# A change to a kernel

A Trainium2 kernel in raw Bass. Each change is traced through the code before it is run; then its result is given, and at the end why.

## The inputs

From the reference program:

~~~python
kernel_name = 'mk_adaln_d1_jaxref_r8_e50d73'
_drawn_inputs = setup_inputs
def setup_inputs(seed: int=0):
    np.random.seed(seed)
    _w = jnp.asarray
    def _L0_attn_setup():
        import jax, jax.numpy as jnp
        import numpy as np
        H, D, R, S, K, EV = (8, 32, 6, 2, 2, 2)
        HID = 256
        DV = D * EV
        KEY_DIM = H * D
        VAL_DIM = KEY_DIM * EV
        key = jax.random.key(seed)
        ks = jax.random.split(key, 9)
        b, t = (2, 128)
        def lin(k, fan_in, shape):
            return jax.random.normal(k, shape, jnp.float32) * fan_in ** (-0.5)
        return {'hidden_states': jax.random.normal(ks[0], (b, t, HID), jnp.float32), 'Wq': lin(ks[1], HID, (HID, KEY_DIM)), 'Wk': lin(ks[2], HID, (HID, KEY_DIM)), 'Wv': lin(ks[3], HID, (HID, VAL_DIM)), 'Wq_exp': lin(ks[4], D, (H, D, D * R)), 'Wk_exp': lin(ks[5], D, (H, D, D * R)), 'Wgate': lin(ks[6], D, (D, R - S)), 'Wg': lin(ks[7], HID, (HID, VAL_DIM)), 'Wo': lin(ks[8], VAL_DIM, (VAL_DIM, HID))}
    _L0_attn_in = _L0_attn_setup()
    def _L0_ffn_setup():
        import jax, jax.numpy as jnp
        import numpy as np
        def ternary_quantize(t, threshold, scale):
            return jnp.where(t > threshold, scale, jnp.where(t < -threshold, -scale, 0.0)).astype(t.dtype)
        key = jax.random.key(seed)
        k1, k2, k3 = jax.random.split(key, 3)
        B, S, D = (4, 512, 256)
        x = jax.random.normal(k1, (B, S, D), dtype=jnp.float32)
        weight = jax.random.normal(k2, (D, D), dtype=jnp.float32) * 0.02
        rram_variation = jax.random.normal(k3, (D, D), dtype=jnp.float32) * 0.05
        return {'x': x, 'weight': weight, 'rram_variation': rram_variation}
    _L0_ffn_in = _L0_ffn_setup()
    _L0_c = _w((lambda *s: np.random.randn(*s).astype(np.float32) * 0.05)(8, 256))
    _L0_wmod = _w((lambda *s: np.random.randn(*s).astype(np.float32) * 0.05)(256, 6 * 256) * 256 ** (-0.5))
    _d = {'L0_attn_hidden_states': _L0_attn_in['hidden_states'], 'L0_attn_Wq': _L0_attn_in['Wq'], 'L0_attn_Wk': _L0_attn_in['Wk'], 'L0_attn_Wv': _L0_attn_in['Wv'], 'L0_attn_Wq_exp': _L0_attn_in['Wq_exp'], 'L0_attn_Wk_exp': _L0_attn_in['Wk_exp'], 'L0_attn_Wgate': _L0_attn_in['Wgate'], 'L0_attn_Wg': _L0_attn_in['Wg'], 'L0_attn_Wo': _L0_attn_in['Wo'], 'L0_ffn_weight': _L0_ffn_in['weight'], 'L0_ffn_rram_variation': _L0_ffn_in['rram_variation'], 'L0_c': _L0_c, 'L0_wmod': _L0_wmod}
    _x0 = _d['L0_attn_hidden_states']
    _d['L0_attn_hidden_states'] = jax.random.normal(jax.random.fold_in(jax.random.key(seed), 1), (8, 512, 256), dtype=_x0.dtype)
    del _x0
    return _d
def setup_inputs(seed=0):
    import zlib
    import numpy as np
    out = dict(_drawn_inputs(seed))
    spreads = {}
    factors = {'L0_attn_Wq': 7.058,
     'L0_attn_Wk': 7.278,
     'L0_attn_Wv': 5.675,
     'L0_attn_Wq_exp': 7.311,
     'L0_attn_Wk_exp': 7.384,
     'L0_attn_Wgate': 8.0,
     'L0_attn_Wg': 5.993,
     'L0_attn_Wo': 5.659,
     'L0_ffn_rram_variation': 8.0}
    for name, (base, spread) in spreads.items():
        noise = np.random.default_rng([zlib.crc32(name.encode()), seed]).standard_normal(out[name].shape)
        drawn = base * np.exp(spread * noise) if base else spread * noise
        out[name] = jnp.asarray(drawn.astype(out[name].dtype))
    for name, factor in factors.items():
        out[name] = (out[name] * factor).astype(out[name].dtype)
    return out
~~~

## The kernel

This version passes the check below. Parts that the changes do not touch are left out, as marked.

~~~python
from contextlib import ExitStack
import numpy as np
import concourse.bass as bass
from concourse import mybir
F32 = mybir.dt.float32
F32R = mybir.dt.float32r
BF16 = mybir.dt.bfloat16
ALU = mybir.AluOpType
ACT = mybir.ActivationFunctionType
X = mybir.AxisListType.X
NB, T, HID = 8, 512, 256
H, D, R, S = 8, 32, 6, 2
NE = R - S
DV = 2 * D
P = 128
QT = T // P
KC = HID // P
VC = H * DV // P
HG = P // D
SLOTS = S + 2
SCALE = float(D) ** -0.5
BIG = 1.0e30
EPS = 1e-5
FLT_MIN = 1.17549435e-38
TH_X, SC_X, TH_W, SC_W = 0.33, 0.5, 0.2, 0.6
STEPS = 2 * QT
MIX_FROM = 3
TILES = H * STEPS
RING = 3
V1 = (H - 2) * DV
KINDS = {
# ... lines 32 to 34 left out
def kind_at(i):
    return {-1: "pre", 0: "first", NB - 1: "last", NB: "tail"}.get(i, "mid")
def mixing(w):
    return (0, w) if w >= 0 else (-1, H + w)
def beside(kind, w, j):
    scores, before, after = KINDS[kind]
# ... lines 41 to 69 left out
AUX = {k: [x for w in range(H) for j in range(STEPS) for x in beside(k, w, j)] for k in KINDS}
ON_DVE = ("g", "lg", "un", "PV", "ao", "ff")
def every(x):
    return True
def by_dve(x):
    return x[0] in ON_DVE
def by_act(x):
    return x[0] not in ON_DVE
def started(i, which):
    n = {k: sum(map(which, a)) for k, a in AUX.items()}
    if isinstance(i, int):
        return sum(n[kind_at(k)] for k in range(-1, i))
    return i * n["mid"] + (n["pre"] + n["first"] - n["mid"])
def nth(i, kind, item, which):
    if item in AUX[kind]:
        a = AUX[kind]
        return started(i, which) + sum(map(which, a[:a.index(item) + 1]))
    old = item[:-1] + (item[-1] + 1,)
    kinds = {kind_at(i - 1)} if isinstance(i, int) else {"first", "mid"}
    left = {sum(map(which, AUX[k][AUX[k].index(old) + 1:])) for k in kinds}
    assert len(left) == 1, (item, kinds)
    return started(i, which) + (-left.pop())
def bank_of(kind, item):
    return (len(AUX[kind]) - AUX[kind].index(item)) % 2
def bank_before(kind, item):
    n = AUX[kind].index(item)
    if n >= 2:
        return AUX[kind][n - 2]
    if kind == "pre":
        return None
    old = AUX["pre" if kind == "first" else "last" if kind == "tail" else "mid"]
    x = old[-1] if bank_of(kind, item) == 1 else old[-2]
    return x[:-1] + (x[-1] - 1,)
def build(nc, x, wq, wk, wv, wq_exp, wk_exp, wgate, wg, wo, ffn_w_t, ffn_r_t, c_t, wmod, ident_in, gates, out):
    ctx = ExitStack()
    with ctx:
        def sb(name, shape, dt=F32):
            return ctx.enter_context(nc.sbuf_tensor(name, shape, dt))
        def sem(name):
            return ctx.enter_context(nc.semaphore(name))
        Wq = sb("Wq", [P, KC, HID])
        Wk = sb("Wk", [P, KC, HID])
        Wv = sb("Wv", [P, KC, H * DV])
        Wg = sb("Wg", [P, KC, H * DV])
        Wo = sb("Wo", [P, VC, HID])
# ... lines 115 to 119 left out
        ident = sb("ident", [P, P])
        identb = sb("identb", [P, P], BF16)
        ones = sb("ones", [P, 1])
        ffnW = sb("ffnW", [P, KC, HID])
        cT = sb("cT", [P, KC, NB])
        siluc = sb("siluc", [P, KC, NB])
        modT = sb("modT", [P, 4 * KC, NB])
        order = sb("order", [P, 1, NE])
# ... lines 128 to 130 left out
        xn = sb("xn", [P, QT, HID])
# ... lines 132 to 142 left out
        G = QT * H
        def small(name, n=NE):
            return sb(name, [P, G, n])
# ... lines 146 to 149 left out
        RW, NM, Z = small("RW", SLOTS), small("NM", SLOTS), small("Z", SLOTS)
        RWn, NMn, Zn = small("RWn", SLOTS), small("NMn", SLOTS), small("Zn", SLOTS)
# ... lines 152 to 157 left out
        QR = sb("QR", [P, 2, 2, T])
        KR = sb("KR", [P, 2, T])
        M = sb("M", [P, 2, 3, T], BF16)
# ... lines 161 to 165 left out
        probs = sb("probs", [P, 2, QT, SLOTS, T])
        AT = sb("AT", [P, 2, QT, T])
        scores = [ctx.enter_context(nc.psum_tensor(f"scores{i}", [P, 2, T], F32)) for i in range(RING)]
        aux = [ctx.enter_context(nc.psum_tensor(f"aux{i}", [P, T], F32)) for i in range(2)]
        wmodF = probs[:, 0, 0:2, :, :].rearrange("p a b c -> p (a b c)")[:, 0:KC * 6 * HID].rearrange(
            "p (k m) -> p k m", k=KC)
        ffnL = probs[:, 1, 0, :, :].rearrange("p b c -> p (b c)")[:, 0:2 * KC * HID].rearrange(
            "p (a k m) -> p a k m", a=2, k=KC)
        ffnA = probs[:, 1, 0, :, :].rearrange("p b c -> p (b c)")[:, 2 * KC * HID:4 * KC * HID].rearrange(
            "p (a k m) -> p a k m", a=2, k=KC)
        ec = gT[:, 0, 0:KC * NB].rearrange("p (k b) -> p k b", k=KC)
        gates_row = probs[0:NB, 0, 1, 2, :].rearrange("b (g c) -> b g c", g=2)
        gates_tmp = probs[0:NB, 0, 1, 3, :].rearrange("b (g c) -> b g c", g=2)
# ... lines 179 to 185 left out
        blocks_loaded = sem("blocks_loaded")
# ... lines 187 to 189 left out
        gates_full = sem("gates_full")
        gates_ready = sem("gates_ready")
        gates_stored = sem("gates_stored")
        gate_loaded = sem("gate_loaded")
        masks_loaded = [sem("masks_loaded_even"), sem("masks_loaded_odd")]
        qk_low = sem("qk_low")
        q_masked = sem("q_masked")
        qk_packed = [sem("qk_packed_even"), sem("qk_packed_odd")]
        weights_loaded = sem("weights_loaded")
        c_exp = sem("c_exp")
        silu_ready = sem("silu_ready")
        consts_ready = sem("consts_ready")
        pro_full = sem("pro_full")
        x_for_norm = sem("x_for_norm")
# ... lines 204 to 219 left out
        bias_ready = sem("bias_ready")
# ... lines 221 to 227 left out
        dve_chain = sem("dve_chain")
        pool_chain = sem("pool_chain")
        pool_passed = sem("pool_passed")
        W_DMAS = 10
        WAIT_W = 16 * W_DMAS
        PACK = 16 * 8
        LOWS = [("q", 0), ("q", 1), ("k", 0), ("k", 1)]
        QKPACK = 16 * 4
        MASKS = 16 * 3
        block = ctx.enter_context(nc.Block())
        def aux_is_full(eng, i, kind, item):
            eng.wait_ge(aux_full, nth(i, kind, item, every))
        def taken(eng, i, kind, item):
            if by_dve(item):
                eng.wait_ge(dve_took, nth(i, kind, item, by_dve))
            else:
                eng.wait_ge(act_took, nth(i, kind, item, by_act))
        def bank(kind, item):
            return aux[bank_of(kind, item)]
        def iterations(eng, body):
            body(-1, "pre")
            body(0, "first")
            with eng.Fori(1, NB - 1) as i:
                body(i, "mid")
            body(NB - 1, "last")
            body(NB, "tail")
        @block.sync
        def _(sp):
            for src, dst in ((wq, Wq), (wk, Wk), (wv, Wv), (wg, Wg), (wo, Wo)):
                sp.dma_start(dst[:], src.rearrange("(k p) m -> p k m", p=P)).then_inc(weights_loaded, 16)
            sp.dma_start(wmodF, wmod.rearrange("(k p) m -> p k m", p=P)).then_inc(weights_loaded, 16)
            for n, src in enumerate((wq_exp, wk_exp)):
                sp.dma_start(raw[:, n], src.rearrange("h d c -> d h c")).then_inc(raw_loaded, 16)
            sp.dma_start(ffnL[:, 0], ffn_w_t.rearrange("(k p) m -> p k m", p=P)).then_inc(weights_loaded, 16)
            sp.dma_start(ffnL[:, 1], ffn_r_t.rearrange("(k p) m -> p k m", p=P)).then_inc(weights_loaded, 16)
            sp.dma_start(cT[:], c_t.rearrange("(k p) m -> p k m", p=P)).then_inc(weights_loaded, 16)
            sp.dma_start(ident[:], ident_in).then_inc(weights_loaded, 16)
            sp.wait_ge(zeroed, 3)
            for g in range(HG):
                sp.dma_start(WgateB[D * g:D * (g + 1), g, :], wgate).then_inc(blocks_loaded, 16)
            sp.wait_ge(low_split, 4)
            for n, (dst_r, dst_s) in enumerate(((WqR, WqS), (WkR, WkS))):
                for src, dst in ((splitR[:, n], dst_r[:]), (splitS[:, n, :, 0::2], dst_s[:, :, 0, :]),
                                 (splitS[:, n, :, 1::2], dst_s[:, :, 2, :])):
                    for part in range(2):
                        for r in range(2):
                            sp.dma_start(dst[2 * D * part + r:2 * D * (part + 1):2].bitcast(F32),
                                         src[:, part].bitcast(F32)).then_inc(blocks_loaded, 16)
            sp.wait_ge(gates_ready, 1)
            sp.dma_start(gates, gates_row.rearrange("b g c -> b (g c)")).then_inc(gates_stored, 16)
            sp.wait_ge(gates_stored, 16)
            def rows_of(a, i):
                return a[bass.ds(i, 1), :, :].rearrange("a (t p) c -> p (a t) c", p=P)
            def load_gate(b, which):
                sp.dma_start(gate[:], gates[bass.ds(b, 1), which * HID:(which + 1) * HID].broadcast_to((P, HID))
                             ).then_inc(gate_loaded, 16)
            def pack_qk(h):
                rows = slice(D * (h % HG), D * (h % HG + 1))
                for n, src in enumerate((qT, kT)):
                    for r in range(2):
                        sp.dma_start(qkpack[2 * D * r:2 * D * (r + 1), h % 2, n, :].bitcast(F32),
                                     src[rows, h // HG, :, :].bitcast(F32)).then_inc(qk_packed[h % 2], 16)
            def body(i, kind):
                scores_, before, after = KINDS[kind]
                if kind == "pre":
                    sp.dma_start(xn[:], rows_of(x, 0)).then_inc(x_for_norm, 16)
                for w in range(H):
                    h = (w + 1) % H
                    rel = (w + 1) // H
                    if (rel == 0 and scores_) or (rel == 1 and after):
                        a = h % 2
                        if a == 0:
                            sp.wait_ge(low_ready, (i + rel) * H + (h + 2))
                        elif w > 0 or kind != "first":
                            sp.wait_ge(scores_full, i * TILES + STEPS * w)
                        for qk, parts in ((0, (0, 0, 1, 1)), (1, (0, 1, 0, 1))):
                            for r, part in enumerate(parts):
                                sp.dma_start(
                                    pack[D * r:D * (r + 1), a, qk, :, :].bitcast(F32),
                                    stage[S * D * a:S * D * (a + 1), qk, part, :].bitcast(F32),
                                ).then_inc(packed[a], 16)
                    if w % 2 == 0:
                        rel, h = (w + 2) // H, (w + 2) % H
                        if (rel == 0 and scores_) or (rel == 1 and after):
                            if rel == 1:
                                sp.wait_ge(qk_low, (i + 1) * (2 * KC) + (1 + LOWS.index(("k", 0))))
                            else:
                                aux_is_full(sp, i, kind, ("qR", w, 0))
                            pack_qk(h)
                            if scores_:
                                aux_is_full(sp, i, kind, ("qR", w + 1, 0))
                            pack_qk(h + 1)
                    if w == 2 and before:
                        taken(sp, i, kind, ("ao", 1, -1))
                        load_gate(i - 1, 1)
                    if w == 4 and kind != "pre" and after:
                        aux_is_full(sp, i, kind, ("ff", 1, -1) if before else ("hT", KC - 1, 0))
                        sp.dma_start(xn[:], rows_of(x, i + 1)).then_inc(x_for_norm, 16)
                    if w == 5 and before:
                        sp.wait_ge(out_ready, i)
                        sp.dma_start(rows_of(out, i - 1), xh[:]).then_inc(out_stored, 16)
                    if w == 5 and scores_:
                        sp.dma_start(xs[:], rows_of(x, i)).then_inc(x_for_sum, 16)
                        load_gate(i, 0)
            iterations(sp, body)
            sp.wait_ge(out_stored, 16 * NB)
        @block.gpsimd
        def _(pool):
            for dst in (WgateB[:], WqS[:, :, 1, :].bitcast(F32), WkS[:, :, 1, :].bitcast(F32)):
                nc.gpsimd.memset(dst, 0.0).then_inc(zeroed, 1)
            nc.gpsimd.memset(halfneg[:], -0.5).then_inc(pool_chain, 1)
            pool.wait_ge(pool_chain, 1)
            def root(b, k):
                pool.wait_ge(eps_ready[k], b + 1)
                nc.gpsimd.tensor_tensor(rstd[:], veps[:], halfneg[:], ALU.pow).then_inc(rstd_ready[k], 1)
            def body(i, kind):
                scores_, before, after = KINDS[kind]
                def low_part(item, dst, high, sem_):
                    if item[0] != "q":
                        taken(pool, i, kind, item)
                    nc.gpsimd.tensor_tensor(dst, dst.bitcast(F32), high.bitcast(F32), ALU.subtract).then_inc(sem_, 1)
                def low_of_qk(name, n):
                    dst = qT if name == "q" else kT
                    low_part((name, n, 1), dst[:, n, 1, :], dst[:, n, 0, :], qk_low)
                def mix_shared(rel, h, t):
                    b = i + rel
                    for s in range(S):
                        e = probs[:, h % 2, t, s, :]
                        last = nc.gpsimd.tensor_scalar(e, e, coef[:, h % 2, t, s:s + 1], 1.0, ALU.mult, ALU.mult)
                    last.then_inc(scaled, 1)
                    pool.wait_ge(scaled, b * (H * QT) + (h * QT + t + 1))
                    nc.gpsimd.tensor_tensor(probs[:, h % 2, t, 0, :], probs[:, h % 2, t, 0, :],
                                            probs[:, h % 2, t, 1, :], ALU.add).then_inc(half_mixed, 1)
                def mask_queries(rel, h):
                    a = h % 2
                    taken(pool, i, kind, ("qR", h, rel))
                    pool.wait_ge(masks_loaded[a], (i + rel) * (MASKS * H // 2) + MASKS * (h // 2 + 1))
                    nc.gpsimd.tensor_tensor(QR[:, a, 1, :], QR[:, a, 0, :], M[:, a, 1, :], ALU.mult).then_inc(q_masked, 1)
                    pool.wait_ge(q_masked, (i + rel) * (2 * H) + (2 * h + 1))
                    nc.gpsimd.tensor_tensor(QR[:, a, 0, :], QR[:, a, 0, :], M[:, a, 0, :], ALU.mult).then_inc(q_masked, 1)
                for w in range(H):
                    nxt, rel = (w + 1) % H, (w + 1) // H
                    prepares = (rel == 0 and scores_) or (rel == 1 and after)
                    if w == 6 and after:
                        aux_is_full(pool, i, kind, ("lg", 1))
                        low_of_qk("q", 0)
                        low_of_qk("q", 1)
                        low_of_qk("k", 0)
                    if prepares and nxt % 2 == 0:
                        for n, name in enumerate(("QS", "KS")):
                            low_part((name, nxt // 2, rel), stage[:, n, 1, :], stage[:, n, 0, :], low_ready)
                    if w == 5 and after:
                        root(i + 1, 0)
                    back, h = mixing(w - 1)
                    mixes = (back == 0 and scores_) or (back == -1 and before)
                    if mixes:
                        pool.wait_ge(coef_ready, (i + back) * H + (h + 1))
                        pool.sem_inc(pool_passed, 1)
                    for t in range(QT):
                        if mixes:
                            mix_shared(back, h, t)
                        if prepares and t == (1 if w < H - 1 else 3):
                            mask_queries(rel, nxt)
                    if w == 2 and before:
                        root(i - 1, 1)
                    if w == 7 and after:
                        low_of_qk("k", 1)
            iterations(pool, body)
        @block.scalar
        def _(act):
            act.wait_ge(weights_loaded, WAIT_W)
            nc.scalar.activation(ec, cT[:], ACT.Exp, scale=-1.0).then_inc(c_exp, 1)
            act.wait_ge(consts_ready, 1)
            def body(i, kind):
                scores_, before, after = KINDS[kind]
                def take(item, dst, func=ACT.Copy, src=None, **kw):
                    aux_is_full(act, i, kind, item)
                    src = bank(kind, item)[:] if src is None else src
                    return nc.scalar.activation(dst, src, func, **kw).then_inc(act_took, 1)
                def load_masks(h):
                    for n in range(3):
                        row = 3 * NE * h + NE * n
                        nc.scalar.dma_start(
                            M[:, h % 2, n, :],
                            ohT[row:row + NE, :].rearrange("e (o t) -> e o t", o=1).broadcast_to((NE, D, T))
                        ).then_inc(masks_loaded[h % 2], 16)
                def high_and_value(item, dst):
                    aux_is_full(act, i, kind, item)
                    nc.scalar.activation(dst[:, 0, :], bank(kind, item)[:], ACT.Copy)
                    take(item, dst[:, 1, :].bitcast(F32))
                for w in range(H):
                    for j in range(STEPS):
                        for item in beside(kind, w, j):
# ... lines 421 to 425 left out
                            elif name in ("q", "k"):
                                if scores_:
                                    for a in range(2):
                                        act.wait_ge(qk_packed[a], (i + 1) * (QKPACK * H // 2))
                                high_and_value(item, (qT if name == "q" else kT)[:, n])
                            elif name == "v":
# ... lines 432 to 458 left out
                        if j == 1 and w < H - 1 and scores_:
                            if w > 0 or before:
                                act.wait_ge(scores_full, i * TILES + STEPS * w)
                            load_masks(w + 1)
                        if after and (w, j) == (6, 2):
                            taken(act, i, kind, ("lg", 1))
                            nc.scalar.activation(ls[:], ls[:], ACT.Exp).then_inc(lexp_ready, 1)
                        if scores_:
                            t, routed = j // 2, j % 2
                            m = w * STEPS + j
                            tile = scores[m % RING]
                            act.wait_ge(bias_ready, i * TILES + (m + 1))
                            if routed == 0 and (w >= 2 or before):
                                rel, h = mixing(w - 2)
# ... lines 473 to 483 left out
        @block.vector
        def _(dve):
            CHAIN = 512
            dve.wait_ge(weights_loaded, WAIT_W)
            nc.vector.tensor_copy(identb[:], ident[:])
            dve.wait_ge(raw_loaded, 32)
            def halves(n):
                return ((splitR[:, n], raw[:, n, :, S * D:R * D]),
                        (splitS[:, n].rearrange("p l h (d e) -> p l h d e", e=S),
                         raw[:, n, :, 0:S * D].rearrange("p h (e d) -> p h d e", e=S)))
# ... lines 494 to 498 left out
            for n in range(2):
                for dst, src in halves(n):
                    nc.vector.tensor_tensor(dst[:, 1], src, dst[:, 0].bitcast(F32), ALU.subtract).then_inc(low_split, 1)
            nc.vector.memset(ones[:], 1.0)
            for e in range(NE):
                nc.vector.memset(order[:, 0, e:e + 1], float(NE - e))
            for a, shared in ((Zn, BIG), (NMn, 0.0)):
                nc.vector.memset(a[:, :, 0:S], shared)
            nc.vector.tensor_scalar(ffnA[:, 0], ffnL[:, 0], TH_W, SC_W, ALU.is_gt, ALU.mult)
            nc.vector.tensor_scalar(ffnA[:, 1], ffnL[:, 0], -TH_W, SC_W, ALU.is_lt, ALU.mult).then_inc(dve_chain, 1)
            dve.wait_ge(dve_chain, 1)
            nc.vector.tensor_tensor(ffnA[:, 0], ffnA[:, 0], ffnA[:, 1], ALU.subtract).then_inc(dve_chain, 1)
            dve.wait_ge(dve_chain, 2)
            nc.vector.tensor_tensor(ffnW[:], ffnA[:, 0], ffnL[:, 1], ALU.add)
            dve.wait_ge(c_exp, 1)
            nc.vector.tensor_scalar(ec, ec, 1.0, None, ALU.add).then_inc(dve_chain, 1)
            dve.wait_ge(dve_chain, 3)
            nc.vector.reciprocal(ec, ec).then_inc(dve_chain, 1)
            dve.wait_ge(dve_chain, 4)
            nc.vector.tensor_tensor(siluc[:], ec, cT[:], ALU.mult).then_inc(silu_ready, 1)
            dve.wait_ge(pro_full, 1)
            mod_ps = aux[0][:, 0:4 * KC * NB].rearrange("p (k b) -> p k b", b=NB)
            for half in range(2):
                s0 = 2 * KC * half
                nc.vector.tensor_copy(modT[:, s0:s0 + KC], mod_ps[:, s0:s0 + KC])
                last = nc.vector.tensor_scalar(modT[:, s0 + KC:s0 + 2 * KC], mod_ps[:, s0 + KC:s0 + 2 * KC],
                                               1.0, None, ALU.add)
            last.then_inc(consts_ready, 1)
            dve.wait_ge(gates_full, 1)
            raw_gates = aux[1][0:NB, :].rearrange("b (g c) -> b g c", g=2)
            nc.vector.tensor_scalar(gates_tmp, raw_gates, 0.0, None, ALU.is_ge)
            nc.vector.tensor_scalar(gates_row, raw_gates, 0.0, None, ALU.is_lt).then_inc(dve_chain, 1)
            dve.wait_ge(dve_chain, 5)
            nc.vector.scalar_tensor_tensor(gates_tmp, raw_gates, 0.25, gates_tmp, ALU.max, ALU.mult)
            nc.vector.scalar_tensor_tensor(gates_row, raw_gates, -0.25, gates_row, ALU.min, ALU.mult).then_inc(dve_chain, 1)
            dve.wait_ge(dve_chain, 6)
            nc.vector.tensor_tensor(gates_row, gates_tmp, gates_row, ALU.add).then_inc(gates_ready, 1)
            dve.wait_ge(gates_ready, 1)
            PRO = 6
            def over_e(a):
                return a[:].rearrange("p (g o) -> p g o", o=1).broadcast_to((P, G, NE))
            def by_tile(a):
                return a.rearrange("p (t h) e -> p t h e", t=QT)
            def body(i, kind):
                scores_, before, after = KINDS[kind]
                count = [0]
                def mark(ins):
                    count[0] += 1
                    ins.then_inc(dve_chain, 1)
                    return count[0]
                def need(n):
                    dve.wait_ge(dve_chain, i * CHAIN + (PRO + CHAIN + n))
                def link(ins):
                    need(mark(ins))
                def statistics(k, rows):
                    for t in range(QT):
                        n = mark(nc.vector.bn_stats(stats[:, t, :], rows[:, t, :]))
                    need(n)
                    nc.vector.tensor_tensor(mv[:, 0], stats[:, :, 1], stats[:, :, 4], ALU.add)
                    nc.vector.tensor_tensor(mv[:, 1], stats[:, :, 1], stats[:, :, 4], ALU.subtract)
                    link(nc.vector.tensor_tensor(mv[:, 2], stats[:, :, 2], stats[:, :, 5], ALU.add))
                    nc.vector.tensor_scalar(mv[:, 0], mv[:, 0], 0.5, None, ALU.mult)
                    nc.vector.tensor_scalar(mv[:, 2], mv[:, 2], 1.0 / HID, EPS, ALU.mult, ALU.add)
                    link(nc.vector.scalar_tensor_tensor(mv[:, 1], mv[:, 1], 0.25, mv[:, 1], ALU.mult, ALU.mult))
                    nc.vector.tensor_tensor(veps[:], mv[:, 1], mv[:, 2], ALU.add).then_inc(eps_ready[k], 1)
                def normalise(b, k, rows, dst):
                    dve.wait_ge(rstd_ready[k], b + 1)
                    for t in range(QT):
                        last = nc.vector.tensor_scalar(dst[:, t, :], rows[:, t, :], mv[:, 0, t:t + 1], rstd[:, t:t + 1],
                                                       ALU.subtract, ALU.mult)
                    last.then_inc(xh_ready[k], 1)
                def first_max(src, top, dst):
                    yield link(nc.vector.tensor_reduce(top[:], src[:], X, ALU.max))
                    yield link(nc.vector.tensor_tensor(eq[:], src[:], over_e(top), ALU.is_equal))
                    yield link(nc.vector.tensor_tensor(eq[:], eq[:], order[:].broadcast_to((P, G, NE)), ALU.mult))
                    yield link(nc.vector.tensor_reduce(r1[0][:], eq[:], X, ALU.max))
                    yield link(nc.vector.tensor_tensor(dst, eq[:], over_e(r1[0]), ALU.is_equal))
                oh0 = rm[:, :, 0, :]
                oh1 = rm[:, :, 1, :]
                def route_scores(b):
                    dve.wait_ge(lexp_ready, b + 1)
                    yield link(nc.vector.tensor_reduce(r1[1][:], ls[:], X, ALU.add))
                    yield link(nc.vector.reciprocal(r1[2][:], r1[1][:]))
                    yield link(nc.vector.tensor_tensor(ls[:], ls[:], over_e(r1[2]), ALU.mult))
                    yield from first_max(ls, r1[3], oh0)
                    yield link(nc.vector.scalar_tensor_tensor(ls[:], oh0, -2.0, ls[:], ALU.mult, ALU.add))
                def route_second():
                    yield from first_max(ls, r1[4], oh1)
                    yield link(nc.vector.scalar_tensor_tensor(r1[5][:], r1[4][:], FLT_MIN, r1[4][:], ALU.is_ge, ALU.mult))
                    yield link(nc.vector.tensor_tensor(r1[6][:], r1[3][:], r1[5][:], ALU.add))
                    yield link(nc.vector.reciprocal(r1[6][:], r1[6][:]))
                    nc.vector.tensor_tensor(r1[3][:], r1[3][:], r1[6][:], ALU.mult)
                    yield link(nc.vector.tensor_tensor(r1[5][:], r1[5][:], r1[6][:], ALU.mult))
                    yield link(nc.vector.scalar_tensor_tensor(r1[7][:], r1[3][:], 1.0, r1[5][:], ALU.add, ALU.add))
                    yield link(nc.vector.reciprocal(r1[7][:], r1[7][:]))
# ... lines 594 to 606 left out
                def route_counts():
                    taken(dve, i, kind, ("un", 1))
                    masked = unmasked[:].rearrange("p (o h) e -> p o h e", o=1).broadcast_to((P, QT, H, NE))
                    for n, oh in enumerate((oh0, oh1)):
                        link(nc.vector.tensor_tensor(by_tile(eq[:]), by_tile(oh), masked, ALU.mult))
                        link(nc.vector.tensor_reduce(NMn[:, :, S + n], eq[:], X, ALU.add))
                    link(nc.vector.tensor_scalar(Zn[:, :, S:SLOTS], NMn[:, :, S:SLOTS], 0.5, BIG, ALU.is_lt, ALU.mult))
                def coefficients(b, h):
                    dve.wait_ge(ez_ready, b * H + (h + 1))
                    cf = coef[:, h % 2]
                    link(nc.vector.tensor_tensor(cf, ez[:, h % 2], by_tile(NM[:])[:, :, h, :], ALU.mult))
                    link(nc.vector.tensor_tensor(cf, cf, den[:, h % 2], ALU.add))
                    link(nc.vector.reciprocal(cf, cf))
                    nc.vector.tensor_tensor(cf, cf, by_tile(RW[:])[:, :, h, :], ALU.mult).then_inc(coef_ready, 1)
                def mix(h, t, s):
                    acc = probs[:, h % 2, t, 0, :]
                    return nc.vector.scalar_tensor_tensor(acc, probs[:, h % 2, t, s, :], coef[:, h % 2, t, s:s + 1],
                                                          acc, ALU.mult, ALU.add)
                def present(rel):
                    return scores_ if rel == 0 else before
                def gated(item, which):
                    dve.wait_ge(gate_loaded, (i - 1) * 32 + (16 * which + 16))
                    aux_is_full(dve, i, kind, item)
                    for r in range(2):
                        last = nc.vector.tensor_tensor(
                            xh[:, 2 * item[1] + r, :], bank(kind, item)[:, r * HID:(r + 1) * HID], gate[:],
                            ALU.mult)
                    last.then_inc(dve_took, 1)
                slot_in = [0]
                def mix_one(w, j):
                    for back, n in ((1, j - MIX_FROM), (2, j - MIX_FROM + STEPS)):
                        rel, h = mixing(w - back)
                        if present(rel) and 0 <= n < STEPS:
                            t = n // 2
                            if n % 2 == 0:
                                dve.wait_ge(half_mixed, (i + rel) * (H * QT) + (h * QT + t + 1))
                                slot_in[0] = mark(mix(h, t, S))
                            else:
                                if (w, j) != (0, 0):
                                    need(slot_in[0])
                                mix(h, t, S + 1).then_inc(mixed, 1)
                for w in range(H):
                    for j in range(STEPS):
# ... lines 650 to 670 left out
                        for item in beside(kind, w, j):
# ... lines 672 to 676 left out
                            elif name == "g":
                                dve.wait_ge(tanh_ready, i * VC + (n + 1))
                                nc.vector.scalar_tensor_tensor(gT[:, n, :], gT[:, n, :], 1.0, bank(kind, item)[:],
                                                               ALU.add, ALU.mult).then_inc(dve_took, 1)
                            elif name == "lg":
                                aux_is_full(dve, i, kind, item)
                                lg_ps = bank(kind, item)[:, 0:G * NE].rearrange("p (g e) -> p g e", e=NE)
                                link(nc.vector.tensor_reduce(r1[0][:], lg_ps, X, ALU.max))
                                nc.vector.tensor_tensor(ls[:], lg_ps, over_e(r1[0]), ALU.subtract).then_inc(dve_took, 1)
                            elif name == "un":
                                aux_is_full(dve, i, kind, item)
                                nc.vector.tensor_scalar(
                                    unmasked[:], bank(kind, item)[:, 0:H * NE].rearrange("p (h e) -> p h e", e=NE),
                                    -1.0, float(T), ALU.mult, ALU.add).then_inc(dve_took, 1)
                            elif name == "ao":
                                gated(item, 0)
                            elif name == "ff":
                                gated(item, 1)
                        if not scores_:
                            mix_one(w, j)
                        if before:
                            if (w, j) == (2, 6):
                                dve.wait_ge(x_for_sum, i * 16)
                                taken(dve, i, kind, ("ao", 1, -1))
# ... lines 701 to 712 left out
                            if (w, j) == (4, 0):
                                need(compared)
                                nc.vector.tensor_tensor(h2, above, h2, ALU.subtract).then_inc(xq_ready, 1)
                            if (w, j) == (4, 7):
                                taken(dve, i, kind, ("ff", 1, -1))
                                nc.vector.tensor_tensor(xh[:], xs[:], xh[:], ALU.add).then_inc(out_ready, 1)
                            if (w, j) == (7, 6):
                                dve.wait_ge(out_stored, i * 16)
                        if after:
                            if (w, j) == (5, 0):
                                dve.wait_ge(x_for_norm, i * 16 + 32)
                                statistics(0, xn)
                            if (w, j) == (5, 2):
# ... lines 726 to 747 left out
        def _(pe):
            def mm(out_, lhs, rhs, start=True, stop=True, **kw):
                return nc.tensor.matmul(out_, lhs, rhs, start=start, stop=stop, **kw)
            pe.wait_ge(silu_ready, 1)
            pe.wait_ge(weights_loaded, WAIT_W)
            for k, at in enumerate((0, 1, 3, 4)):
                for c in range(KC):
                    col = (KC * k + c) * NB
# ... lines 756 to 758 left out
            last.then_inc(pro_full, 1)
            for g, at in enumerate((2, 5)):
                for kc in range(KC):
                    last = mm(aux[1][0:NB, g * HID:(g + 1) * HID], siluc[:, kc, :],
                              wmodF[:, kc, at * HID:(at + 1) * HID], kc == 0, kc == KC - 1)
            last.then_inc(gates_full, 1)
            pe.wait_ge(gates_ready, 1)
            pe.wait_ge(blocks_loaded, 16 * (HG + 24))
            def body(i, kind):
                scores_, before, after = KINDS[kind]
                def qk_is_packed(i, h, rel):
                    pe.wait_ge(qk_packed[h % 2], (i + rel) * (QKPACK * H // 2) + QKPACK * (h // 2 + 1))
                def product(item):
                    name, n, b = item[0], item[1], i + item[-1]
# ... lines 773 to 776 left out
                    if name in ("hT", "h2T"):
                        k = int(name == "h2T")
                        pe.wait_ge(xh_ready[k], b + 1)
                        for t in range(QT):
                            last = mm(ps[:, P * t:P * (t + 1)], (xh if k else xn)[:, t, P * n:P * (n + 1)], ident[:],
# ... lines 782 to 794 left out
                                last = mm(ps[:, P * t:P * (t + 1)], hT[:, kc, P * t:P * (t + 1)], Wv[:, kc, V1:H * DV],
                                          kc == 0, kc == KC - 1)
                    elif name == "lg":
                        taken(pe, i, kind, ("q", KC - 1, 1))
                        for t in range(QT):
                            for c in range(KC):
                                col = (t * H + c * HG) * NE
                                last = mm(ps[:, col:col + HG * NE], qT[:, c, 1, P * t:P * (t + 1)].bitcast(F32),
                                          WgateB[:].rearrange("p h e -> p (h e)"))
                    elif name == "un":
                        pe.wait_ge(kmask_ready, b + 1)
                        for t in range(QT):
                            last = mm(ps[:, 0:H * NE], ones[:].broadcast_to((P, P)),
                                      kmask[:, t * H:(t + 1) * H, :].rearrange("p h e -> p (h e)"), t == 0, t == QT - 1)
                    elif name == "oT":
                        pe.wait_ge(onehot_ready, b + 1)
                        for t in range(QT):
                            last = mm(ps[0:3 * H * NE, P * t:P * (t + 1)],
# ... lines 813 to 823 left out
                    elif name == "AT":
                        t = item[2]
                        pe.wait_ge(mixed, b * (H * QT) + (n * QT + t + 1))
                        for k in range(QT):
                            last = mm(ps[:, P * k:P * (k + 1)], probs[:, n % 2, t, 0, P * k:P * (k + 1)],
# ... lines 829 to 879 left out
def kernel(**inputs):
# ... lines 881 to 891 left out
    args = [nc.dram_tensor(k, a.shape, mybir.dt.from_np(a.dtype), kind="ExternalInput").ap() for k, a in arrays.items()]
    args.append(nc.dram_tensor("gates", (NB, 2 * HID), F32, kind="Internal").ap())
    args.append(nc.dram_tensor("out", (NB, T, HID), F32, kind="ExternalOutput").ap())
# ... lines 895 to 898 left out
~~~

## The check

Each version is built for the chip and then run in the instruction-level simulator with its race detector on. The run must end, and the outputs must be finite and agree with the reference within bounds. A version can fail by a data race, a semaphore race, a deadlock, NaN or inf, wrong values, a read of memory that it has not written, or a refusal by the build. The simulator fills memory that was never written with NaN and refuses most reads of bytes that still belong to an earlier tile.

## Change 1, to the kernel above

~~~diff
--- before.py
+++ after.py
@@ -89,6 +89,10 @@
     left = {sum(map(which, AUX[k][AUX[k].index(old) + 1:])) for k in kinds}
     assert len(left) == 1, (item, kinds)
     return started(i, which) + (-left.pop())
+def latest(kind, *items):
+    if items[0] in AUX[kind]:
+        return max(items, key=AUX[kind].index)
+    return max(items, key=lambda x: AUX["mid"].index(x[:-1] + (x[-1] + 1,)))
 def bank_of(kind, item):
     return (len(AUX[kind]) - AUX[kind].index(item)) % 2
 def bank_before(kind, item):
@@ -195,7 +199,9 @@
         qk_low = sem("qk_low")
         q_masked = sem("q_masked")
         qk_packed = [sem("qk_packed_even"), sem("qk_packed_odd")]
-        weights_loaded = sem("weights_loaded")
+        c_loaded = sem("c_loaded")
+        first_loaded = sem("first_loaded")
+        later_loaded = sem("later_loaded")
         c_exp = sem("c_exp")
         silu_ready = sem("silu_ready")
         consts_ready = sem("consts_ready")
@@ -228,8 +234,7 @@
         dve_chain = sem("dve_chain")
         pool_chain = sem("pool_chain")
         pool_passed = sem("pool_passed")
-        W_DMAS = 10
-        WAIT_W = 16 * W_DMAS
+        FIRST_DMAS, LATER_DMAS = 4, 5
         PACK = 16 * 8
         LOWS = [("q", 0), ("q", 1), ("k", 0), ("k", 1)]
         QKPACK = 16 * 4
@@ -253,18 +258,23 @@
             body(NB, "tail")
         @block.sync
         def _(sp):
-            for src, dst in ((wq, Wq), (wk, Wk), (wv, Wv), (wg, Wg), (wo, Wo)):
-                sp.dma_start(dst[:], src.rearrange("(k p) m -> p k m", p=P)).then_inc(weights_loaded, 16)
-            sp.dma_start(wmodF, wmod.rearrange("(k p) m -> p k m", p=P)).then_inc(weights_loaded, 16)
+            def rows_of(a, i):
+                return a[bass.ds(i, 1), :, :].rearrange("a (t p) c -> p (a t) c", p=P)
+            sp.dma_start(xn[:], rows_of(x, 0)).then_inc(x_for_norm, 16)
+            sp.dma_start(cT[:], c_t.rearrange("(k p) m -> p k m", p=P)).then_inc(c_loaded, 16)
+            sp.dma_start(wmodF, wmod.rearrange("(k p) m -> p k m", p=P)).then_inc(first_loaded, 16)
+            sp.dma_start(ident[:], ident_in).then_inc(first_loaded, 16)
             for n, src in enumerate((wq_exp, wk_exp)):
                 sp.dma_start(raw[:, n], src.rearrange("h d c -> d h c")).then_inc(raw_loaded, 16)
-            sp.dma_start(ffnL[:, 0], ffn_w_t.rearrange("(k p) m -> p k m", p=P)).then_inc(weights_loaded, 16)
-            sp.dma_start(ffnL[:, 1], ffn_r_t.rearrange("(k p) m -> p k m", p=P)).then_inc(weights_loaded, 16)
-            sp.dma_start(cT[:], c_t.rearrange("(k p) m -> p k m", p=P)).then_inc(weights_loaded, 16)
-            sp.dma_start(ident[:], ident_in).then_inc(weights_loaded, 16)
+            for src, dst in ((wq, Wq), (wk, Wk)):
+                sp.dma_start(dst[:], src.rearrange("(k p) m -> p k m", p=P)).then_inc(first_loaded, 16)
             sp.wait_ge(zeroed, 3)
             for g in range(HG):
                 sp.dma_start(WgateB[D * g:D * (g + 1), g, :], wgate).then_inc(blocks_loaded, 16)
+            for src, dst in ((wv, Wv), (wg, Wg), (wo, Wo)):
+                sp.dma_start(dst[:], src.rearrange("(k p) m -> p k m", p=P)).then_inc(later_loaded, 16)
+            for n, src in enumerate((ffn_w_t, ffn_r_t)):
+                sp.dma_start(ffnL[:, n], src.rearrange("(k p) m -> p k m", p=P)).then_inc(later_loaded, 16)
             sp.wait_ge(low_split, 4)
             for n, (dst_r, dst_s) in enumerate(((WqR, WqS), (WkR, WkS))):
                 for src, dst in ((splitR[:, n], dst_r[:]), (splitS[:, n, :, 0::2], dst_s[:, :, 0, :]),
@@ -273,11 +283,6 @@
                         for r in range(2):
                             sp.dma_start(dst[2 * D * part + r:2 * D * (part + 1):2].bitcast(F32),
                                          src[:, part].bitcast(F32)).then_inc(blocks_loaded, 16)
-            sp.wait_ge(gates_ready, 1)
-            sp.dma_start(gates, gates_row.rearrange("b g c -> b (g c)")).then_inc(gates_stored, 16)
-            sp.wait_ge(gates_stored, 16)
-            def rows_of(a, i):
-                return a[bass.ds(i, 1), :, :].rearrange("a (t p) c -> p (a t) c", p=P)
             def load_gate(b, which):
                 sp.dma_start(gate[:], gates[bass.ds(b, 1), which * HID:(which + 1) * HID].broadcast_to((P, HID))
                              ).then_inc(gate_loaded, 16)
@@ -289,8 +294,6 @@
                                      src[rows, h // HG, :, :].bitcast(F32)).then_inc(qk_packed[h % 2], 16)
             def body(i, kind):
                 scores_, before, after = KINDS[kind]
-                if kind == "pre":
-                    sp.dma_start(xn[:], rows_of(x, 0)).then_inc(x_for_norm, 16)
                 for w in range(H):
                     h = (w + 1) % H
                     rel = (w + 1) // H
@@ -312,10 +315,10 @@
                             if rel == 1:
                                 sp.wait_ge(qk_low, (i + 1) * (2 * KC) + (1 + LOWS.index(("k", 0))))
                             else:
-                                aux_is_full(sp, i, kind, ("qR", w, 0))
+                                aux_is_full(sp, i, kind, latest(kind, ("qR", w, 0), ("kR", w, 0), ("KS", w // 2, 0)))
                             pack_qk(h)
                             if scores_:
-                                aux_is_full(sp, i, kind, ("qR", w + 1, 0))
+                                aux_is_full(sp, i, kind, latest(kind, ("qR", w + 1, 0), ("kR", w + 1, 0)))
                             pack_qk(h + 1)
                     if w == 2 and before:
                         taken(sp, i, kind, ("ao", 1, -1))
@@ -329,6 +332,11 @@
                     if w == 5 and scores_:
                         sp.dma_start(xs[:], rows_of(x, i)).then_inc(x_for_sum, 16)
                         load_gate(i, 0)
+                    if kind == "pre" and w == H - 1:
+                        sp.wait_ge(gates_ready, 1)
+                        sp.dma_start(gates, gates_row.rearrange("b g c -> b (g c)")).then_inc(gates_stored, 16)
+                    if kind == "first" and w == 4:
+                        sp.wait_ge(gates_stored, 16)
             iterations(sp, body)
             sp.wait_ge(out_stored, 16 * NB)
         @block.gpsimd
@@ -395,11 +403,13 @@
             iterations(pool, body)
         @block.scalar
         def _(act):
-            act.wait_ge(weights_loaded, WAIT_W)
+            act.wait_ge(c_loaded, 16)
             nc.scalar.activation(ec, cT[:], ACT.Exp, scale=-1.0).then_inc(c_exp, 1)
             act.wait_ge(consts_ready, 1)
             def body(i, kind):
                 scores_, before, after = KINDS[kind]
+                if kind == "first":
+                    act.wait_ge(gates_stored, 16)
                 def take(item, dst, func=ACT.Copy, src=None, **kw):
                     aux_is_full(act, i, kind, item)
                     src = bank(kind, item)[:] if src is None else src
@@ -484,8 +494,17 @@
         @block.vector
         def _(dve):
             CHAIN = 512
-            dve.wait_ge(weights_loaded, WAIT_W)
-            nc.vector.tensor_copy(identb[:], ident[:])
+            dve.wait_ge(c_exp, 1)
+            nc.vector.tensor_scalar(ec, ec, 1.0, None, ALU.add).then_inc(dve_chain, 1)
+            dve.wait_ge(dve_chain, 1)
+            nc.vector.reciprocal(ec, ec).then_inc(dve_chain, 1)
+            dve.wait_ge(dve_chain, 2)
+            nc.vector.tensor_tensor(siluc[:], ec, cT[:], ALU.mult).then_inc(silu_ready, 1)
+            nc.vector.memset(ones[:], 1.0)
+            for e in range(NE):
+                nc.vector.memset(order[:, 0, e:e + 1], float(NE - e))
+            for a, shared in ((Zn, BIG), (NMn, 0.0)):
+                nc.vector.memset(a[:, :, 0:S], shared)
             dve.wait_ge(raw_loaded, 32)
             def halves(n):
                 return ((splitR[:, n], raw[:, n, :, S * D:R * D]),
@@ -499,23 +518,8 @@
             for n in range(2):
                 for dst, src in halves(n):
                     nc.vector.tensor_tensor(dst[:, 1], src, dst[:, 0].bitcast(F32), ALU.subtract).then_inc(low_split, 1)
-            nc.vector.memset(ones[:], 1.0)
-            for e in range(NE):
-                nc.vector.memset(order[:, 0, e:e + 1], float(NE - e))
-            for a, shared in ((Zn, BIG), (NMn, 0.0)):
-                nc.vector.memset(a[:, :, 0:S], shared)
-            nc.vector.tensor_scalar(ffnA[:, 0], ffnL[:, 0], TH_W, SC_W, ALU.is_gt, ALU.mult)
-            nc.vector.tensor_scalar(ffnA[:, 1], ffnL[:, 0], -TH_W, SC_W, ALU.is_lt, ALU.mult).then_inc(dve_chain, 1)
-            dve.wait_ge(dve_chain, 1)
-            nc.vector.tensor_tensor(ffnA[:, 0], ffnA[:, 0], ffnA[:, 1], ALU.subtract).then_inc(dve_chain, 1)
-            dve.wait_ge(dve_chain, 2)
-            nc.vector.tensor_tensor(ffnW[:], ffnA[:, 0], ffnL[:, 1], ALU.add)
-            dve.wait_ge(c_exp, 1)
-            nc.vector.tensor_scalar(ec, ec, 1.0, None, ALU.add).then_inc(dve_chain, 1)
-            dve.wait_ge(dve_chain, 3)
-            nc.vector.reciprocal(ec, ec).then_inc(dve_chain, 1)
-            dve.wait_ge(dve_chain, 4)
-            nc.vector.tensor_tensor(siluc[:], ec, cT[:], ALU.mult).then_inc(silu_ready, 1)
+            dve.wait_ge(first_loaded, 16 * FIRST_DMAS)
+            nc.vector.tensor_copy(identb[:], ident[:])
             dve.wait_ge(pro_full, 1)
             mod_ps = aux[0][:, 0:4 * KC * NB].rearrange("p (k b) -> p k b", b=NB)
             for half in range(2):
@@ -524,17 +528,21 @@
                 last = nc.vector.tensor_scalar(modT[:, s0 + KC:s0 + 2 * KC], mod_ps[:, s0 + KC:s0 + 2 * KC],
                                                1.0, None, ALU.add)
             last.then_inc(consts_ready, 1)
-            dve.wait_ge(gates_full, 1)
-            raw_gates = aux[1][0:NB, :].rearrange("b (g c) -> b g c", g=2)
-            nc.vector.tensor_scalar(gates_tmp, raw_gates, 0.0, None, ALU.is_ge)
-            nc.vector.tensor_scalar(gates_row, raw_gates, 0.0, None, ALU.is_lt).then_inc(dve_chain, 1)
-            dve.wait_ge(dve_chain, 5)
-            nc.vector.scalar_tensor_tensor(gates_tmp, raw_gates, 0.25, gates_tmp, ALU.max, ALU.mult)
-            nc.vector.scalar_tensor_tensor(gates_row, raw_gates, -0.25, gates_row, ALU.min, ALU.mult).then_inc(dve_chain, 1)
-            dve.wait_ge(dve_chain, 6)
-            nc.vector.tensor_tensor(gates_row, gates_tmp, gates_row, ALU.add).then_inc(gates_ready, 1)
-            dve.wait_ge(gates_ready, 1)
-            PRO = 6
+            dve.wait_ge(consts_ready, 1)
+            PRO = 2
+            def gates_and_ffn(link):
+                dve.wait_ge(gates_full, 1)
+                raw_gates = scores[0][0:NB, 0, :].rearrange("b (g c) -> b g c", g=2)
+                nc.vector.tensor_scalar(gates_tmp, raw_gates, 0.0, None, ALU.is_ge)
+                link(nc.vector.tensor_scalar(gates_row, raw_gates, 0.0, None, ALU.is_lt))
+                nc.vector.scalar_tensor_tensor(gates_tmp, raw_gates, 0.25, gates_tmp, ALU.max, ALU.mult)
+                link(nc.vector.scalar_tensor_tensor(gates_row, raw_gates, -0.25, gates_row, ALU.min, ALU.mult))
+                nc.vector.tensor_tensor(gates_row, gates_tmp, gates_row, ALU.add).then_inc(gates_ready, 1)
+                dve.wait_ge(later_loaded, 16 * LATER_DMAS)
+                nc.vector.tensor_scalar(ffnA[:, 0], ffnL[:, 0], TH_W, SC_W, ALU.is_gt, ALU.mult)
+                link(nc.vector.tensor_scalar(ffnA[:, 1], ffnL[:, 0], -TH_W, SC_W, ALU.is_lt, ALU.mult))
+                link(nc.vector.tensor_tensor(ffnA[:, 0], ffnA[:, 0], ffnA[:, 1], ALU.subtract))
+                link(nc.vector.tensor_tensor(ffnW[:], ffnA[:, 0], ffnL[:, 1], ALU.add))
             def over_e(a):
                 return a[:].rearrange("p (g o) -> p g o", o=1).broadcast_to((P, G, NE))
             def by_tile(a):
@@ -694,6 +702,8 @@
                                 gated(item, 1)
                         if not scores_:
                             mix_one(w, j)
+                        if kind == "pre" and (w, j) == (6, 0):
+                            gates_and_ffn(link)
                         if before:
                             if (w, j) == (2, 6):
                                 dve.wait_ge(x_for_sum, i * 16)
@@ -749,7 +759,7 @@
             def mm(out_, lhs, rhs, start=True, stop=True, **kw):
                 return nc.tensor.matmul(out_, lhs, rhs, start=start, stop=stop, **kw)
             pe.wait_ge(silu_ready, 1)
-            pe.wait_ge(weights_loaded, WAIT_W)
+            pe.wait_ge(first_loaded, 16 * FIRST_DMAS)
             for k, at in enumerate((0, 1, 3, 4)):
                 for c in range(KC):
                     col = (KC * k + c) * NB
@@ -759,13 +769,15 @@
             last.then_inc(pro_full, 1)
             for g, at in enumerate((2, 5)):
                 for kc in range(KC):
-                    last = mm(aux[1][0:NB, g * HID:(g + 1) * HID], siluc[:, kc, :],
+                    last = mm(scores[0][0:NB, 0, g * HID:(g + 1) * HID], siluc[:, kc, :],
                               wmodF[:, kc, at * HID:(at + 1) * HID], kc == 0, kc == KC - 1)
             last.then_inc(gates_full, 1)
-            pe.wait_ge(gates_ready, 1)
-            pe.wait_ge(blocks_loaded, 16 * (HG + 24))
+            pe.wait_ge(consts_ready, 1)
             def body(i, kind):
                 scores_, before, after = KINDS[kind]
+                if kind == "first":
+                    pe.wait_ge(gates_ready, 1)
+                    pe.wait_ge(later_loaded, 16 * LATER_DMAS)
                 def qk_is_packed(i, h, rel):
                     pe.wait_ge(qk_packed[h % 2], (i + rel) * (QKPACK * H // 2) + QKPACK * (h // 2 + 1))
                 def product(item):
@@ -795,6 +807,8 @@
                                 last = mm(ps[:, P * t:P * (t + 1)], hT[:, kc, P * t:P * (t + 1)], Wv[:, kc, V1:H * DV],
                                           kc == 0, kc == KC - 1)
                     elif name == "lg":
+                        if kind == "pre":
+                            pe.wait_ge(blocks_loaded, 16 * (HG + 24))
                         taken(pe, i, kind, ("q", KC - 1, 1))
                         for t in range(QT):
                             for c in range(KC):
~~~

### Trace

**Step 1. The hunks.**
- `latest` is added: a build-time choice among aux items.
- `weights_loaded` becomes `c_loaded`, `first_loaded` and `later_loaded`, with `FIRST_DMAS, LATER_DMAS = 4, 5`.
- SP: loads are reordered, `xn` comes first, and the gates store moves to the end of "pre". Its wait moves to "first" w=4.
- SP: `pack_qk` waits for the latest of qR, kR and KS.
- ACT: waits `c_loaded`, then `gates_stored` at "first".
- DVE: silu and memsets go first. Gates and `ffnW` move into `gates_and_ffn` at pre (6,0), and `PRO` becomes 2.
- PE: gate products move from `aux[1]` to `scores[0]`. The waits on `gates_ready`, `blocks_loaded` and Wv/Wg/Wo move into the body.

**Step 2. Do the DMA counts match?** `first_loaded` gets wmodF, ident, Wq and Wk, so 4 × 16 = 64. `later_loaded` gets Wv, Wg, Wo and two ffnL halves, so 80. `c_loaded` gets cT, 16. Every wait asks for the full sum, which is what the Trainium skill's DMA page requires before data counts as landed. `x_for_norm` still gets one load before pre, and DVE waits `i * 16 + 32` = 16 at i=-1.

**Step 3. Who covers each first read?** ACT reads cT after `c_loaded`. DVE reads cT after `c_exp`, which follows that ACT read. PE reads siluc after `silu_ready`, and wmodF after `first_loaded`. DVE copies ident after `first_loaded`. PE reads Wq and Wk after the same wait. Wv, Wg and Wo are awaited at "first". Whether some product in pre reads Wv (the `V1:H * DV` product) depends on `beside`, which is left out. The V1 columns belong to heads 6 and 7 of an iteration, whose scores run inside it, so nothing printed places that product in pre.

**Step 4. DVE chain.** The prologue now increments `dve_chain` at the `+1.0` and at the reciprocal, for a total of 2. `PRO = 2` agrees. In pre, `need(n)` waits -512 + 2 + 512 + n = 2 + n. `gates_and_ffn(link)` marks through the same counter, so its five links get consecutive numbers. Lines 494 to 498 hold the high split. The old waits were 1 to 6 with six visible increments, so no hidden chain increment sits there to upset the 2.

The memsets of `order`, `Zn` and `NMn` formerly preceded chained waits. Now they precede `dve.wait_ge(consts_ready, 1)`, met by a later DVE instruction. The queue is strict FIFO and that increment belongs to an engine instruction, so the early writes are covered. `ones` reaches PE through `kmask_ready`, later still.

**Step 5. Gate products in PSUM.** `scores[0][0:NB, 0, 0:512]` is one 2 KiB bank. Group g=0 finishes before g=1 starts, so the second start flag clears bits for finished sums only. DVE reads them after `gates_full`. Can PE overwrite the bank? In pre `scores_` is false, and "first" opens with `pe.wait_ge(gates_ready, 1)`. That comes after both `scalar_tensor_tensor` reads were linked. The score products themselves are left out. Each DVE operation has one PSUM tensor input, which is legal. `aux[0]` is read for `modT`, and PE now waits `consts_ready` before any aux product.

**Step 6. The scratch in `probs`.** wmodF covers floats 0 to 3071 of side 0; gates_row begins at 2048 + 1024 = 3072 and gates_tmp at 3584. ffnL and ffnA take side 1, t=0. In pre Pool mixes nothing and ACT makes no probabilities. In "first" ACT waits `gates_stored` before writing side 0, so the gates DMA has finished reading.

Side 1 is the sharper question: `gates_ready` fires before the ffn arithmetic. ACT's first write there is for h=1, m=8, after `act.wait_ge(bias_ready, 9)`. The producer line of `bias_ready` is not printed, but the name and ring fit DVE work inside "first". DVE gets there only after the final `link` on ffnW has completed. `ffnW` itself is first multiplied for b=0 at i=1, after `xq_ready` from DVE.

**Step 7. Can the new waits form a cycle?** DVE at pre (6,0) needs `gates_full` (PE prologue) and `later_loaded`, issued after only `zeroed`. Nothing there needs pre's lg. SP in pre waits `qk_low` ≥ 3 at w=6, and at w=7 `low_ready` ≥ 2. Both come from Pool, the first after lg and the second after QS and KS of pre. Then it waits `gates_ready`, which DVE has given or will give. ACT waits `gates_stored` only on entering "first", after its share of pre. PE in "first" needs `gates_ready`. SP at "first" w=4 needs its own earlier DMA. No edge returns to a later action.

**Step 8. `blocks_loaded` moved into lg.** WgateB is first read by lg, after the wait. WqS, WqR and the k versions feed QS, KS, qR and kR, whose packed operands need `qk_packed`. SP issues that pack after `qk_low`, and Pool makes that after `("lg", 1)` is full. Hence every such product follows lg on PE. The count 16 × (4 + 24) is unchanged.

The scratch `raw`, `splitR` and `splitS` is defined in left-out lines. Might it overlap `xn` or hT? Split against `xn` was already unordered formerly, since SP issued xn without awaiting the block DMAs. Overlap of raw with xn, or split with hT or qT, cannot be settled here.

**Step 9. `latest`.** At mid w=2 and 4, qR, kR and KS of head w are prepared in the body's earlier window, so each is present. At w=0 the first item is absent and the shifted forms are ranked in "mid", as `nth` also resolves them to the previous body. The w+1 pair excludes KS, whose pair was covered by the earlier wait. The wait does not become earlier, and it concerns items issued before packing. A PE product that needs this pack comes for the next pair.

**Step 10. gates in DRAM.** `load_gate` is first called at "first" w=5, after the w=4 wait for 16. At w=2 it needs `before`, false in "first".

**Step 11. Weighing.** No printed line shows a fault. The riskiest new access is `scores[0]` and the `probs` scratch staying live into pre; `pe.wait_ge(gates_ready, 1)` and ACT's `gates_stored` wait close the printed part, with `bias_ready` for ffn. The remaining risk is unseen aliasing of the split scratch or a Wv product in pre, either of which would appear as a data race. The forecast is that it passes.

Verdict before the run: it passes the check (chance of passing: 77 in 100).

### Result

The version passed the check.

## Why change 1 passed

A near version failed with a data race:

~~~text
RaceCondition: Single-core race (core 0)
WRITE(probs) without proper synchronization with prior op READ(probs) that updates gates_stored to 16, but this WRITE only waited on gates_stored >= 0. The prior op is SDMA packets on HWDGE queue of SP (qSPDynamicHW) engines 0,1,2,3,4,5,6,7 (#57 on engine 0).
Prior Instruction I-114 :  SP DMACopy wait:S[gates_ready]>=1 out=[dt.float32@gates_set:[[512, 8], [1, 512]]] in=[dt.float32@probs_set+3072:[[16384, 8], [1, 512]]] queue=qSPDynamicHW mode=Copy oob_is_err=True cce_op=AluOpType.bypass single_packet=False ant_dge_precooked=True  update:S[gates_stored]+=16
[cut]
~~~

From that version to this one:

~~~diff
--- before.py
+++ after.py
@@ -409,4 +409,6 @@
             def body(i, kind):
                 scores_, before, after = KINDS[kind]
+                if kind == "first":
+                    act.wait_ge(gates_stored, 16)
                 def take(item, dst, func=ACT.Copy, src=None, **kw):
                     aux_is_full(act, i, kind, item)
~~~

The SP queue now issues the gates store at the end of `"pre"` and goes on without waiting. That DMA reads `gates_row`, which is `probs[0:NB, 0, 1, 2, :]`: float 1 × 2048 + 2 × 512 = 3072 of side 0, the `probs_set+3072` in the message. The first head of `"first"` refills side 0. SP's own `sp.wait_ge(gates_stored, 16)` at w=4 guards its later `load_gate`, and does not hold back that refill.

The line that keeps the case right is `if kind == "first": act.wait_ge(gates_stored, 16)`. It is the whole difference from the near version, whose message says the WRITE "only waited on gates_stored >= 0" against the store I-114. The writer is cut from the message. It is likely ACT's probability write, since a wait on ACT cures it.

The deciding rule comes from the message, and the Trainium skill agrees: the completion semaphore's full count shows that a DMA has finished. Waiting for `gates_ready` orders a consumer after the DVE, not after the store's read.

In the kernel before the change SP waited for `gates_stored` before issuing the first `xn` load, so everything derived from x followed the store. Moving that load first, the store behind the packs of `"pre"` and its wait to w=4 of `"first"` removed this protection.

On a chip. No chip run of this version is shown, and a pass in the simulator leaves that open.

The trace in hindsight. Step 6 decided it: it places `gates_row` at float 3072 and closes the refill of side 0 with ACT's `gates_stored` wait, which the near run confirms. Step 5 is false in "both `scalar_tensor_tensor` reads were linked": only the `gates_row` one is passed to `link`; the `gates_tmp` one is covered because it precedes it on the same queue. The other recounted numbers hold: 64, 80, `PRO` 2, five links, `qk_low` 3, `low_ready` 2, `bias_ready` 9, 24 block DMAs.

Steps 3, 6, 8 and 9 rested on left-out lines: the Wv product's place, the producer of `bias_ready`, the split scratch, and `beside`. The pass settles in the simulator that none of these gave a reported race.

To carry over. When a DMA's wait is moved later or off the start-up path, list every engine that next writes the DMA's source and check that each is ordered after the completion semaphore, not merely after the data was ready to send.
